# A change to a kernel

A Trainium2 kernel in raw Bass. Each change is traced through the code before it is run; then its result is given, and at the end why.

## The inputs

From the reference program:

~~~python
kernel_name = 'mk_conv_preact_d4_conv_nchw16_e4bbe3'
~~~

The reference program's inputs, by name, type and shape:

~~~text
x: float32 [16, 16, 256, 256]
L0_conv_weight: float32 [16, 16, 3, 3]
L1_conv_W1: float32 [4, 1, 3, 3]
L1_conv_b1: float32 [4]
L1_conv_Wred: float32 [1, 4, 1, 1]
L1_conv_bred: float32 [1]
L1_conv_Wspan: float32 [9, 1, 1, 1]
L1_conv_bspan: float32 [9]
L1_conv_W2: float32 [16, 64, 3, 3]
L1_conv_b2: float32 [16]
L1_conv_Weca: float32 [3]
L2_conv_w: float32 [16]
L2_conv_b: float32 [1]
~~~

## The kernel

This version passes the check below. Parts that the changes do not touch are left out, as marked.

~~~python
from contextlib import ExitStack
import concourse.bass as bass
from concourse import mybir
IMAGES, CHANNELS, SIDE = 16, 16, 256
FEATURES = 4
# ... lines 6 to 11 stand in the diff
P = 128
GROUPS = 4
ROW_N = CHANNELS * PAD
EULER = 2.718281828459045
XSLOTS = 2
WINDOW = 6
WINDOWS = 21
STEPS = (WINDOWS + 1) // 2
PARTS = 4
Y_SLOTS = 4
# ... lines 22 to 28 stand in the diff
TAPS = 6
def window_pairs(s):
    if s == 0:
# ... lines 32 to 41 left out
        for part in range(PARTS):
# ... lines 43 to 47 left out
PASSES, REST = pass_table()
def build(nc, x, consts, n_scr, out):
# ... lines 50 to 54 left out
    with ctx:
        def sb(name, shape):
            return ctx.enter_context(nc.sbuf_tensor(name, shape, f32))
        def sem(name):
            return ctx.enter_context(nc.semaphore(name))
        xt = sb("xt", [P, XSLOTS * BLOCKS, PAD])
        rt = sb("rt", [P, 4, 2, GROUPS * PAD])
        hs = sb("hs", [P, 2 * BLOCK * PAD])
        near_t = sb("near_t", [P, RING_T, PAD])
        near_b = sb("near_b", [P, RING_B + 2, PAD])
        ft = sb("ft", [P, GROUPS, 2, PAD])
# ... lines 66 to 85 stand in the diff
        expo = sb("expo", [P, 2])
        bnx, bn1, bn3 = (sb(n, [P, PAIRS, 6]) for n in ("bnx", "bn1", "bn3"))
        mvh, gsh, tvh = sb("mvh", [P, 2]), sb("gsh", [P, 4]), sb("tvh", [P, 4])
        mvt, gst, tvt = sb("mvt", [P, 2]), sb("gst", [P, 4]), sb("tvt", [P, 4])
        rs = [sb(f"rs{k}", [P, 2]) for k in range(4)]
        nb0 = sb("nb0", [P, 1])
        sv_new, sv = sb("sv_new", [P, 4]), sb("sv", [P, 4])
        msum = sb("msum", [P, UNITS])
        pooled = sb("pooled", [P, 1])
# ... lines 95 to 98 left out
        ad = sb("ad", [P, 2])
# ... lines 100 to 110 left out
        acc = sb("acc", [P, 2 * SIDE])
        dots = sb("dots", [P, BLOCKS])
        osc = sb("osc", [P, BLOCKS])
# ... lines 114 to 130 stand in the diff
        f_summed, ft_made, fb_made = sem("f_summed"), sem("ft_made"), sem("fb_made")
        q_summed, q_made = sem("q_summed"), sem("q_made")
        ab_summed, ab_mult, ti_made = sem("ab_summed"), sem("ab_mult"), sem("ti_made")
        nt_loaded = [sem("near_t_even_loaded"), sem("near_t_odd_loaded")]
        nb_loaded = [sem("near_b_even_loaded"), sem("near_b_odd_loaded")]
        c_summed, c_used = sem("c_summed"), sem("c_used")
        pool_ready, logit_ready, glog_ready, gexp_ready = sem("pool_ready"), sem("logit_ready"), sem("glog_ready"), sem("gexp_ready")
        wl_ready, bias2_ready = sem("wl_ready"), sem("bias2_ready")
        z_summed, z_used = sem("z_summed"), sem("z_used")
        ext_ready, ext_turned, ext_wide, lim_ready = sem("ext_ready"), sem("ext_turned"), sem("ext_wide"), sem("lim_ready")
        coef2_ready, y_summed, y_used, y_added = sem("coef2_ready"), sem("y_summed"), sem("y_used"), sem("y_added")
        gate_ready, x2_made, leaky_made = sem("gate_ready"), sem("x2_made"), sem("leaky_made")
        acc_added, means_read, vs_made = sem("acc_added"), sem("means_read"), sem("vs_made")
# ... lines 144 to 150 stand in the diff
        def windows(d):
            return range(2 * d, min(2 * d + 2, WINDOWS))
        def landed(bottom, t):
            dmas = 0
            for v in range(t % 2, t + 1, 2):
                for s in windows(v % STEPS):
                    dmas += len(window_pairs(s)) + (bottom and s == 0)
            return 16 * dmas
# ... lines 159 to 164 stand in the diff
        def following(i):
            return i + 1 if i + 1 < IMAGES else None
        def before(i):
            return i - 1 if i > 0 else None
        def phases(features, middle, late):
# ... lines 170 to 173 left out
            late(IMAGES - 1)
        def y_pairs(d, part):
            return range(8 * d + 2 * part, 8 * d + 2 * part + 2) if d < 2 else ()
# ... lines 177 to 183 stand in the diff
            for dst, src in loads:
                sp.dma_start(dst, src).then_inc(consts_in, 16)
            def load_x(n, k):
                need(sp, x_loaded[k % X_SEMS], (n * (PAIRS // X_SEMS) + k // X_SEMS) * 32)
                for b in (2 * k, 2 * k + 1):
                    src = x[n:n + 1, :, b * BLOCK:(b + 1) * BLOCK, :]
# ... lines 190 to 208 stand in the diff
                for s in windows(d):
                    for slot, pair in window_pairs(s):
                        need(sp, c_summed, i * UNITS + ((pair - RING_T) // 4 + 1 if pair >= RING_T else 0))
                        sp.dma_start(near_t[:, pair % RING_T, 1:SIDE + 1], ti[slot::4, :, s % 2, :]).then_inc(nt_loaded[t % 2], 16)
# ... lines 213 to 222 stand in the diff
                        near_top(i, d - 1)
                    if t is not None and d in OUT_STEPS:
                        store_out(t, OUT_STEPS[d])
                    if n is not None and d in X_STEPS:
# ... lines 227 to 245 stand in the diff
                load_x(0, k)
# ... lines 247 to 255 stand in the diff
        def _(pool):
            fills = [(zero[:, :], 0.0), (expo[:, :], -0.5), (euler[:, :], EULER), (ft[:, :, :, :], 0.0),
                     (near_t[:, :, :], 0.0), (near_b[:, :, :], 0.0)]
# ... lines 259 to 262 left out
            def rstd(img, k, src):
                pool.wait_ge(var_ready[k], img + 1)
                nc.gpsimd.tensor_tensor(rs[k][:, :], src[:, 2:4], expo[:, :], ALU.pow).then_inc(rstd_ready[k], 1)
            def load_r(i, d):
                t = i * STEPS + d
                need(pool, f_summed, 4 * (t - 1))
                for half in (1, 0):
                    for s in windows(d):
                        for g in range(GROUPS):
                            src = n_scr[half * (SIDE // 2) + WINDOW * s:half * (SIDE // 2) + WINDOW * s + 10, g * GROUPS * PAD:]
# ... lines 273 to 275 left out
            def near_bottom(i, d):
                t = i * STEPS + d
                pool.wait_ge(fb_made, 2 * t + 2)
                for s in windows(d):
                    for slot, pair in window_pairs(s):
                        need(pool, c_summed, i * UNITS + ((pair - RING_B) // 4 + 1 if pair >= RING_B else 0))
                        kept = {0: [RING_B], 1: [1, RING_B + 1]}.get(pair, [pair % RING_B])
                        for at in kept:
                            pool.dma_start(near_b[:, at, 1:SIDE + 1], fb[t % 2][slot::4, :, s % 2, :]).then_inc(nb_loaded[t % 2], 16)
            def add_up(t, k):
                if k == 0:
                    nc.gpsimd.memset(acc[:, :], 0.0).then_inc(acc_added, 1)
                pool.wait_ge(acc_added, t * (PAIRS + 1) + k + 1)
                pool.wait_ge(y_added, t * PAIRS + k + 1)
                nc.gpsimd.tensor_tensor(acc[:, :].rearrange("p (b w) -> p b w", w=SIDE), acc[:, :].rearrange("p (b w) -> p b w", w=SIDE),
# ... lines 291 to 297 stand in the diff
                        load_r(i, d + 1)
                    if t is not None and d < 3:
                        for k in (range(0, 6), range(6, 13), range(13, 16))[d]:
# ... lines 301 to 315 left out
                    add_up(t, k)
                rstd(t, 3, tvt)
            rstd(0, 0, tvh)
# ... lines 319 to 325 stand in the diff
                for m, mat in enumerate(mats):
                    last = nc.tensor.matmul(small[:, 2 * m:2 * m + 2], avg[:, mat, :], mv[:, :], start=True, stop=True)
                last.then_inc(group_ready[k], 1)
            def conv1(i, d, half, turn):
                t = i * STEPS + d
                if turn == 0:
                    pe.wait_ge(r_loaded[half][t % 2], loaded(t))
# ... lines 333 to 336 left out
                for g in range(GROUPS):
                    for a in range(2):
                        row = 32 * (2 * turn + a)
                        last = nc.tensor.matmul(psum[32 * g:32 * g + 32, a, 0:SIDE * n], w1[row:row + 30, kind, :],
# ... lines 341 to 366 left out
            def conv2(i, u, k):
# ... lines 368 to 375 left out
                for s in range(4):
# ... lines 377 to 380 left out
                    at = (2 * v + e + kind) % slots
                    if kind == 1 and v == 31:
                        step = RING_B + e - at
                        last = nc.tensor.matmul(bank[rows:rows + 32, :], w2[:, kind, tap, :], ring[:, at:at + step + 1:step, dx:dx + SIDE],
                                                start=(k == 0), stop=(k == TAPS - 1))
                    elif at + 1 < slots:
                        last = nc.tensor.matmul(bank[rows:rows + 32, :], w2[:, kind, tap, :], ring[:, at:at + 2, dx:dx + SIDE],
                                                start=(k == 0), stop=(k == TAPS - 1))
                    else:
                        for j, slot in enumerate((at, 0)):
                            last = nc.tensor.matmul(bank[rows:rows + 32, SIDE * j:SIDE * (j + 1)], w2[:, kind, tap, :],
                                                    ring[:, slot, dx:dx + SIDE], start=False, stop=(k == TAPS - 1 and j == 1))
                if u == UNITS - 1 and k == TAPS - 2:
                    for d in range(3):
                        nc.tensor.matmul(bank[32:64, SIDE:2 * SIDE], w2[:, 1, 3 + d, :], near_b[:, RING_B, d:d + SIDE], start=False, stop=False)
                        nc.tensor.matmul(bank[96:128, SIDE:2 * SIDE], w2[:, 0, d, :], near_t[:, 0, d:d + SIDE], start=False, stop=False)
# ... lines 397 to 414 stand in the diff
            def second(t, i, d, part):
                if t is not None:
                    for k in y_pairs(d, part):
                        layer2(t, k, 1)
                    if d == 2 and part == 0:
                        pe.wait_ge(y_used, (t + 1) * PAIRS)
# ... lines 421 to 423 left out
                        swap(t)
                    if d == 3 and part == 0:
                        pe.wait_ge(vs_made, t + 1)
# ... lines 427 to 438 stand in the diff
                for d in range(STEPS + 1):
                    if d > 0:
                        spans(i, d - 1, 0)
                    if d < STEPS:
                        conv1(i, d, 1, 0)
# ... lines 444 to 475 stand in the diff
                    need(pe, z_used, (t * PAIRS + k - 1) * 2)
                else:
                    need(pe, y_used, t * PAIRS + k - 1)
# ... lines 479 to 506 stand in the diff
                    pe.wait_ge(ext_wide, t + 1)
                    nc.tensor.matmul(small_t[:, 0:2], ext_r[:, :], ident[0:2, 0:2], start=True, stop=True).then_inc(lim_ready, 1)
            def late(t):
                for k in range(PAIRS):
                    layer2(t, k, 1)
                pe.wait_ge(y_used, (t + 1) * PAIRS)
                groups_y(t)
                swap(t)
            head_groups(0)
            head_bias(0)
# ... lines 517 to 523 stand in the diff
                t = i * STEPS + d
                n = len(windows(d))
                act.wait_ge(f_summed, 4 * t + turn + 3)
                if turn == 0:
                    need(act, ab_summed, 2 * t)
                nc.scalar.activation(ft[:, 2 * turn:2 * turn + 2, 0:n, 1:SIDE + 1],
                                     psum[:, 0:2, 0:SIDE * n].rearrange("p a (s w) -> p a s w", w=SIDE),
                                     ACT.Mish, bias=bcol[:, 3:4]).then_inc(ft_made, 1)
# ... lines 532 to 540 left out
            def reduced(i, d):
# ... lines 542 to 545 left out
                nc.scalar.activation(qt[:, :, 0:n, :], psum[:, 4:8, 0:SIDE * n].rearrange("p g (s w) -> p g s w", w=SIDE),
                                     ACT.Relu, bias=bcol[:, 0:1]).then_inc(q_made, 1)
            def output(i, u):
                act.wait_ge(c_summed, i * UNITS + u + 1)
                nc.scalar.activation(psum[:, 2 + u % 2, :], psum[:, 2 + u % 2, :], ACT.Mish, bias=bcol[:, 2:3],
                                     accum_out=msum[:, u:u + 1]).then_inc(c_used, 1)
            def outputs(i, passes):
# ... lines 553 to 558 stand in the diff
                at = (n % XSLOTS) * BLOCKS
# ... lines 560 to 570 stand in the diff
                                     ACT.Identity, scale=inv[:, :], bias=binv[:, :]).then_inc(y_used, 1)
            def out_half(t):
                act.wait_ge(coef3_ready, t + 1)
                for b in range(HALF, BLOCKS):
                    nc.scalar.activation(blocks(t, b, 1), blocks(t, b, 1), ACT.Identity,
                                         scale=osc[:, b:b + 1], bias=obi[:, b:b + 1]).then_inc(out_made[1], 1)
# ... lines 577 to 583 left out
            def features(t, i, n):
                for d in range(STEPS + 1):
# ... lines 586 to 596 left out
                        top(i, d, 1)
                    second(t, i, d, 3)
# ... lines 599 to 615 stand in the diff
                        nc.scalar.activation(n_stage[:, k % N_SLOTS, :, 1:SIDE + 1], blocks(n, 4 * k, 4),
                                             ACT.Identity, scale=sv_new[:, 2:3], bias=sv_new[:, 3:4]).then_inc(n_made, 1)
# ... lines 618 to 623 left out
        @block.vector
        def _(dve):
# ... lines 626 to 632 stand in the diff
            def link(side, ins):
                linked[side] += 1
                ins.then_inc(chain[side], 1)
                dve.wait_ge(chain[side], linked[side])
            def second_moment(k, src, dst):
                V.tensor_copy(dst[:, 0:1], src[:, 0:1])
                V.scalar_tensor_tensor(out=dst[:, 1:2], in0=src[:, 0:1], scalar=src[:, 0:1], in1=src[:, 1:2],
                                       op0=ALU.mult, op1=ALU.add).then_inc(stat_ready[k], 1)
# ... lines 641 to 643 left out
            def group_rstd(side, img, k, sets):
                small, gs, tv = ((small_h, gsh, tvh), (small_t, gst, tvt))[side]
                dve.wait_ge(group_ready[k], img + 1)
                link(side, V.tensor_copy(gs[:, 0:2 * sets], small[:, 0:2 * sets]))
                for s in range(sets):
                    last = V.scalar_tensor_tensor(out=tv[:, s:s + 1], in0=gs[:, 2 * s:2 * s + 1], scalar=gs[:, 2 * s:2 * s + 1],
                                                  in1=gs[:, 2 * s + 1:2 * s + 2], op0=ALU.mult, op1=ALU.subtract)
                link(side, last)
                V.tensor_scalar(tv[:, 2:2 + sets], tv[:, 0:sets], -1.0, 1e-5, ALU.mult, ALU.add).then_inc(var_ready[k], 1)
                dve.wait_ge(rstd_ready[k], img + 1)
            def inverted(i, d, part):
                t = i * STEPS + d
                n = len(windows(d))
                dst = ti[:, :, 0:n, :]
                src = psum[:, 4:8, 0:SIDE * n].rearrange("p g (s w) -> p g s w", w=SIDE)
                dve.wait_ge(ab_summed, 2 * t + part + 1)
                if part == 0:
# ... lines 661 to 663 left out
                    V.tensor_tensor(dst, src, qt[:, :, 0:n, :], ALU.mult).then_inc(ab_mult, 1)
                else:
                    dve.wait_ge(ab_mult, t + 1)
                    V.tensor_tensor(dst, src, dst, ALU.add).then_inc(ti_made, 1)
            def x_moments(n, k):
                dve.wait_ge(x_loaded[k % X_SEMS], (n * (PAIRS // X_SEMS) + k // X_SEMS + 1) * 32)
                V.bn_stats(bnx[:, k, :], blocks(n, 2 * k, 2)).then_inc(x_stats, 1)
            def head_moments(n):
                aggregate(HEAD, n, x_stats, bnx, mvh[:, :])
# ... lines 673 to 685 stand in the diff
                V.reduce_sum(pooled[:, 0:1], msum[:, :], AX.X).then_inc(pool_ready, 1)
            def tail_gate(t):
                dve.wait_ge(logit_ready, t + 1)
                V.tensor_scalar(glog[:, :], small_t[:, 0:1], -1.0 / PIXELS, None, ALU.mult).then_inc(glog_ready, 1)
# ... lines 690 to 693 left out
                V.tensor_scalar(ad[:, 1:2], gate[:, :], sv[:, 3:4], None, ALU.mult).then_inc(gate_ready, 1)
# ... lines 695 to 703 left out
            def tail_bias(t):
                dve.wait_ge(bias2_ready, t + 1)
                link(TAIL, V.tensor_scalar(nb2[:, :], small_t[:, 4:5], bcol[:, 1:2], None, ALU.add))
            def z_extremes(t, k):
                dve.wait_ge(z_summed, t * PAIRS + k + 1)
                V.tensor_reduce(mnmx[:, 0, k:k + 1], psum[:, 2 + k % 2, :], AX.X, ALU.max).then_inc(z_used, 1)
                V.tensor_reduce(mnmx[:, 1, k:k + 1], psum[:, 2 + k % 2, :], AX.X, ALU.min).then_inc(z_used, 1)
# ... lines 711 to 763 left out
            def y_dots(t, half):
                for b in range(HALF):
                    at = HALF * half + b
                    last = V.scalar_tensor_tensor(out=junk[b].rearrange("p (b w) -> p b w", b=1), in0=blocks(t, at, 1), scalar=gm3[:, 0:1],
# ... lines 768 to 770 left out
            def y_gates(t):
                link(TAIL, V.tensor_scalar(dots[:, :], dots[:, :], 0.0, None, ALU.is_gt))
                V.tensor_scalar(osc[:, :], dots[:, :], rs[3][:, 0:1], 1.0, ALU.mult, ALU.add)
                V.tensor_scalar(obi[:, :], dots[:, :], gm3[:, 2:3], None, ALU.mult).then_inc(coef3_ready, 1)
                dve.wait_ge(coef3_ready, t + 1)
            def out_half(t):
                for b in range(HALF):
                    V.tensor_scalar(blocks(t, b, 1), blocks(t, b, 1), osc[:, b:b + 1], obi[:, b:b + 1],
                                    ALU.mult, ALU.add).then_inc(out_made[0], 1)
            def features(t, i, n):
# ... lines 781 to 786 stand in the diff
                                y_added_up(t, k)
                        if d == 2:
                            y_added_up(t, PAIRS)
                            y_moments(t)
                            y_groups(t)
# ... lines 792 to 798 stand in the diff
                    if t is not None:
                        for part in range(2, 4):
                            for k in y_pairs(d, part):
# ... lines 802 to 808 left out
                    if n is not None:
                        for k in X_STEPS.get(d - 1, ()):
                            x_moments(n, k)
# ... lines 812 to 856 stand in the diff
                for k in range(PAIRS + 1):
                    y_added_up(t, k)
# ... lines 859 to 868 left out
            head_weights(0)
            head_bias(0)
            phases(features, middle, late)
# ... lines 872 to 878 stand in the diff
    w2 = np.zeros((P, 2, TAPS, 32), np.float32)
    bcol = np.zeros((P, 6), np.float32)
    bcol[:, 0] = bred[0]
# ... lines 882 to 896 stand in the diff
    for g in range(GROUPS):
        at = 32 * g
# ... lines 899 to 918 left out
    for e in range(2):
        for par in range(2):
            for r in range(2):
                dy = 2 * e + par - r
                if 0 <= dy < 3:
                    for a in range(4):
                        for g in range(4):
                            for f in range(FEATURES):
                                k = ((a * 4 + f) * 2 + par) * 4 + g
                                for dx in range(3):
                                    top = 4 * a + g
# ... lines 930 to 936 stand in the diff
            for r2 in range(BLOCK):
                for c2 in range(CHANNELS):
                    k, m = 16 * r + ch, 16 * r2 + c2
# ... lines 940 to 956 stand in the diff
    import numpy as np
    import concourse.bacc as bacc
# ... lines 959 to 965 left out
    consts = {}
    for name, a in _weights(*weights).items():
        arrays[name + "_dram"] = a
        consts[name] = nc.dram_tensor(name + "_dram", a.shape, f32, kind="ExternalInput").ap()
    n_scr = nc.dram_tensor("normalised", [SIDE + 2, ROW_N], f32, kind="Internal").ap()
# ... lines 971 to 974 left out
~~~

## The check

Each version is built for the chip and then run in the instruction-level simulator with its race detector on. The run must end, and the outputs must be finite and agree with the reference within bounds. A version can fail by a data race, a semaphore race, a deadlock, NaN or inf, wrong values, a read of memory that it has not written, or a refusal by the build. The simulator fills memory that was never written with NaN and refuses most reads of bytes that still belong to an earlier tile.

## Change 1, to the kernel above

~~~diff
--- before.py
+++ after.py
@@ -6,6 +6,7 @@
 BLOCK = 8
 BLOCKS = SIDE // BLOCK
 HALF = BLOCKS // 2
+GROUP = 8
 PAD = SIDE + 2
 PIXELS = SIDE * SIDE
 PAIRS = BLOCKS // 2
@@ -22,7 +23,7 @@
 X_SEMS = 8
 N_SLOTS = 4
 N_PARTS = 8
-OUT_STEPS = {4: (0, 1, 2), 5: (3, 4, 5), 6: (6, 7)}
+OUT_STEPS = {4: range(0, 11), 5: range(11, 22), 6: range(22, 33)}
 X_STEPS = {7: range(0, 6), 8: range(6, 11), 9: range(11, 16)}
 RING_T, RING_B = 16, 18
 UNITS = 16
@@ -66,20 +67,20 @@
         fb = [sb(f"fb{k}", [P, GROUPS, 2, SIDE]) for k in range(2)]
         ti = sb("ti", [P, GROUPS, 2, SIDE])
         qt = sb("qt", [P, GROUPS, 2, SIDE])
-        halo = [hs[0:96, 0:HALF * SIDE].rearrange("p (b w) -> p b w", w=SIDE),
-                rt[0:96, :, :, :].rearrange("p a h w -> p (a h w)")[:, 0:HALF * SIDE].rearrange("p (b w) -> p b w", w=SIDE)]
         n_stage = hs[:, :].rearrange("p (a b w) -> p a b w", a=N_SLOTS, w=PAD)
         yt = hs[:, 0:512 * Y_SLOTS].rearrange("p (a w) -> p a w", w=512)
         junk = [hs[:, SIDE * k:SIDE * (k + 1)] for k in range(16)]
-        w0 = sb("w0", [P, 4, P])
-        w0s = sb("w0s", [P, 4, P])
+        w0 = sb("w0", [P, 6, 32])
+        w0s = sb("w0s", [P, 6, 32])
+        same = sb("same", [P, 6, 32])
+        first = sb("first", [32, PAD])
         w1 = sb("w1", [P, 3, 32])
         wq = sb("wq", [P, 32])
         wab = sb("wab", [P, 2, 2, 3, 32])
         w2 = sb("w2", [P, 2, TAPS, 32])
         wl = sb("wl", [P, P])
         wls = sb("wls", [P, P])
-        avg = sb("avg", [P, 5, P])
+        avg = sb("avg", [P, 4, P])
         ident = sb("ident", [P, P])
         bcol = sb("bcol", [P, 6])
         zero = sb("zero", [P, 129])
@@ -114,17 +115,17 @@
         obi = sb("obi", [P, BLOCKS])
         gm3 = sb("gm3", [P, 4])
         psum = ctx.enter_context(nc.psum_tensor("psum", [P, 8, 512], f32))
-        small_h, small_t, small_y = psum[:, 1, :], psum[:, 5, :], psum[:, 3, 256:]
+        small_h, small_t, small_y = psum[:, 1, :], psum[:, 0, :], psum[:, 3, 256:]
         consts_in, borders_in, const_made = sem("consts_in"), sem("borders_in"), sem("const_made")
         x_loaded = [sem(f"x_{k}_loaded") for k in range(X_SEMS)]
         x_wrapped = sem("x_wrapped")
-        halo_loaded = [sem("halo_top_loaded"), sem("halo_bottom_loaded")]
+        first_kept = sem("first_kept")
         chain = [sem("chain_head"), sem("chain_tail")]
         x_stats, x1_stats, x3_stats = sem("x_stats"), sem("x1_stats"), sem("x3_stats")
         stat_ready, group_ready, var_ready, rstd_ready = (
             [sem(f"{n}_{k}") for k in range(4)] for n in ("stat_ready", "group_ready", "var_ready", "rstd_ready"))
         w0_ready, bias0_ready, nb0_ready = sem("w0_ready"), sem("bias0_ready"), sem("nb0_ready")
-        l0_summed, l0_used = sem("l0_summed"), sem("l0_used")
+        l0_begun, l0_summed, l0_used = sem("l0_begun"), sem("l0_summed"), sem("l0_used")
         n_coef, n_made = sem("n_coef"), sem("n_made")
         n_stored = [sem(f"n_{k}_stored") for k in range(N_SLOTS)]
         r_loaded = [[sem(f"r_{h}_{k}_loaded") for k in range(2)] for h in ("top", "bottom")]
@@ -144,7 +145,7 @@
         swap_summed, coef3_ready, out_stored = sem("swap_summed"), sem("coef3_ready"), sem("out_stored")
         out_made = [sem("out_top_made"), sem("out_bottom_made")]
         MADE = 6
-        HALO_DMAS, OUT_DMAS, R_DMAS = 9, 8, 4
+        OUT_DMAS, R_DMAS = 33, 4
         def need(eng, on, value):
             if value > 0:
                 eng.wait_ge(on, value)
@@ -159,6 +160,27 @@
         LANDED = [[landed(bottom, t) for t in range(IMAGES * STEPS)] for bottom in (False, True)]
         def loaded(t):
             return 16 * R_DMAS * sum(len(windows(v % STEPS)) for v in range(t % 2, t + 1, 2))
+        def landed_n(img, k):
+            dmas = [sum(len(n_parts(j, p)) for p in range(4)) for j in range(N_PARTS)]
+            place = range(k % N_SLOTS, N_PARTS, N_SLOTS)
+            return 16 * (img * sum(dmas[j] for j in place) + sum(dmas[j] for j in place if j <= k))
+        def n_parts(k, p):
+            row = 64 * (k // 2) + 16 * p + 8 * (k % 2) + 1
+            if k == N_PARTS - 1 and p == 3:
+                return [(0, 32, 0, 3, row), (0, 16, 3, 1, row + 6), (16, 16, 3, 1, 0)]
+            return [(0, 32, 0, 4, row)]
+        def out_parts():
+            parts = []
+            for g in range(4):
+                for p in range(4):
+                    for r in range(2):
+                        at, row = 32 * p + 16 * r, 64 * g + 16 * p + r + 1
+                        if (g, p, r) == (3, 3, 1):
+                            parts += [(at, 8 * g, 7, row), (at, 8 * g + 7, 1, 0)]
+                        else:
+                            parts += [(at, 8 * g, 8, row)]
+            return parts
+        OUT_PARTS = out_parts()
         def blocks(img, b, n):
             at = (img % XSLOTS) * BLOCKS + b
             return xt[:, at:at + n, 1:SIDE + 1]
@@ -177,7 +199,7 @@
         block = ctx.enter_context(nc.Block())
         @block.sync
         def _(sp):
-            loads = [(w0[:, :, :], consts["w0"]), (w1[:, :, :], consts["w1"]), (wq[:, :], consts["wq"]),
+            loads = [(w0[:, :, :], consts["w0"]), (same[:, :, :], consts["same"]), (w1[:, :, :], consts["w1"]), (wq[:, :], consts["wq"]),
                      (wab[:, :, :, :, :], consts["wab"]), (w2[:, :, :, :], consts["w2"]),
                      (wl[:, :], consts["wl"]), (avg[:, :, :], consts["avg"]), (ident[:, :], consts["ident"]),
                      (bcol[:, :], consts["bcol"])]
@@ -190,19 +212,6 @@
                     sp.dma_start(xt[:, (n % XSLOTS) * BLOCKS + b, 1:SIDE + 1],
                                  bass.AP(src.tensor, src.offset, [[SIDE, BLOCK], [PIXELS, CHANNELS], [1, SIDE]])
                                  ).then_inc(x_loaded[k % X_SEMS], 16)
-            def load_halo(n, half):
-                b0 = (n % XSLOTS) * BLOCKS + half * HALF
-                wrap = (n % XSLOTS) * BLOCKS + (1 - half) * (BLOCKS - 1)
-                for dx in range(3):
-                    up, down = 32 * dx, 32 * dx + 16
-                    last, first, cols = xt[112:128, :, :], xt[0:16, :, :], slice(dx, dx + SIDE)
-                    if half == 0:
-                        parts = [(up, 1, last, b0, HALF - 1), (up, 0, last, wrap, 1), (down, 0, first, b0 + 1, HALF)]
-                    else:
-                        parts = [(up, 0, last, b0 - 1, HALF), (down, 0, first, b0 + 1, HALF - 1), (down, HALF - 1, first, wrap, 1)]
-                    for at, b, rows, src, n_blocks in parts:
-                        sp.dma_start(halo[half][at:at + 16, b:b + n_blocks, :],
-                                     rows[:, src:src + n_blocks, cols]).then_inc(halo_loaded[half], 16)
             def near_top(i, d):
                 t = i * STEPS + d
                 sp.wait_ge(ti_made, t + 1)
@@ -213,10 +222,12 @@
             def store_out(t, rows):
                 for half in range(2):
                     sp.wait_ge(out_made[half], (t + 1) * HALF)
-                for r in rows:
-                    at = (t % XSLOTS) * BLOCKS
-                    sp.dma_start(out[t:t + 1, :, r:SIDE:BLOCK, :].rearrange("a c b w -> (a c) b w"),
-                                 xt[16 * r:16 * r + 16, at:at + BLOCKS, 1:SIDE + 1]).then_inc(out_stored, 16)
+                for k in rows:
+                    lane, b, n, row = OUT_PARTS[k]
+                    at = (t % XSLOTS) * BLOCKS + b
+                    dst = out[t:t + 1, :, row:, :]
+                    sp.dma_start(bass.AP(dst.tensor, dst.offset, [[PIXELS, CHANNELS], [2 * SIDE, n], [1, SIDE]]),
+                                 xt[lane:lane + CHANNELS, at:at + n, 1:SIDE + 1]).then_inc(out_stored, 16)
             def features(t, i, n):
                 for d in range(STEPS + 1):
                     if d > 0:
@@ -227,19 +238,16 @@
                         need(sp, out_stored, i * OUT_DMAS * 16)
                         for k in X_STEPS[d]:
                             load_x(n, k)
-                    if n is not None and d == STEPS:
-                        sp.wait_ge(x_wrapped, (n + 1) * 2)
-                        load_halo(n, 0)
-                if n is not None:
-                    sp.wait_ge(f_summed, (i + 1) * STEPS * 4)
-                    load_halo(n, 1)
             def middle(t, n):
                 if n is not None:
                     for k in range(N_PARTS):
                         sp.wait_ge(n_made, n * (N_PARTS + N_SLOTS) + (2 * k + 2 if k < N_SLOTS else N_SLOTS + k + 1))
-                        sp.dma_start(n_scr[4 * BLOCK * k + 1:4 * BLOCK * (k + 1) + 1, :]
-                                     .rearrange("(b r) (c w) -> (r c) b w", r=BLOCK, c=CHANNELS),
-                                     n_stage[:, k % N_SLOTS, :, :]).then_inc(n_stored[k % N_SLOTS], 16)
+                        for p in range(4):
+                            for lane, lanes, b, chunks, row in n_parts(k, p):
+                                dst = n_scr[row + 1:row + 2, :]
+                                sp.dma_start(bass.AP(dst.tensor, dst.offset, [[PAD, lanes], [2 * ROW_N, chunks], [1, PAD]]),
+                                             n_stage[32 * p + lane:32 * p + lane + lanes, k % N_SLOTS, b:b + chunks, :]
+                                             ).then_inc(n_stored[k % N_SLOTS], 16)
             def late(t):
                 store_out(t, range(OUT_DMAS))
             for k in range(PAIRS):
@@ -247,9 +255,6 @@
             sp.wait_ge(const_made, MADE)
             for row in (0, SIDE + 1):
                 sp.dma_start(n_scr[row, :].rearrange("(p w) -> p w", w=129), zero[0:ROW_N // 129, :]).then_inc(borders_in, 16)
-            sp.wait_ge(x_wrapped, 2)
-            load_halo(0, 0)
-            load_halo(0, 1)
             phases(features, middle, late)
             sp.wait_ge(out_stored, IMAGES * OUT_DMAS * 16)
         @block.gpsimd
@@ -291,7 +296,7 @@
                                         blocks(t, 2 * k, 2), ALU.add).then_inc(acc_added, 1)
             def features(t, i, n):
                 for k in range(N_SLOTS):
-                    pool.wait_ge(n_stored[k], (i + 1) * 16 * N_PARTS // N_SLOTS)
+                    pool.wait_ge(n_stored[k], landed_n(i, N_PARTS - N_SLOTS + k))
                 load_r(i, 0)
                 for d in range(STEPS):
                     if d + 1 < STEPS:
@@ -319,7 +324,7 @@
             phases(features, middle, late)
         @block.tensor
         def _(pe):
-            pe.wait_ge(consts_in, 144)
+            pe.wait_ge(consts_in, 160)
             pe.wait_ge(const_made, MADE)
             def group_stats(img, k, small, mv, mats):
                 pe.wait_ge(stat_ready[k], img + 1)
@@ -397,18 +402,17 @@
                 if k == TAPS - 1:
                     last.then_inc(c_summed, 1)
             def head_groups(n):
-                if n is not None:
-                    group_stats(n, 0, small_h, mvh, (0, 1))
+                group_stats(n, 0, small_h, mvh, (0,))
             def head_bias(n):
-                if n is not None:
-                    pe.wait_ge(w0_ready, (n + 1) * 4)
-                    for k in range(3):
-                        nc.tensor.matmul(small_h[:, 8:9], w0s[:, k, :], gsh[:, 0:1], start=(k == 0), stop=False)
-                    nc.tensor.matmul(small_h[:, 8:9], w0s[0:96, 3, :], gsh[0:96, 2:3], start=False, stop=True).then_inc(bias0_ready, 1)
+                pe.wait_ge(w0_ready, n + 1)
+                for c in range(4):
+                    for k in range(6):
+                        last = nc.tensor.matmul(small_h[32 * c:32 * c + 32, 8:9], w0s[0:32, k, :], gsh[0:32, 0:1], start=(k == 0), stop=(k == 5))
+                last.then_inc(bias0_ready, 1)
             def tail_logit(t):
                 pe.wait_ge(ti_made, (t + 1) * STEPS)
                 pe.wait_ge(pool_ready, t + 1)
-                nc.tensor.matmul(small_t[:, 0:1], avg[:, 4, :], pooled[:, 0:1], start=True, stop=True).then_inc(logit_ready, 1)
+                nc.tensor.matmul(small_t[:, 0:1], avg[:, 3, :], pooled[:, 0:1], start=True, stop=True).then_inc(logit_ready, 1)
             def tail_bias(t):
                 pe.wait_ge(wl_ready, (t + 1) * 2)
                 nc.tensor.matmul(small_t[:, 4:5], wl[:, :], ab[:, 1:2], start=True, stop=True).then_inc(bias2_ready, 1)
@@ -427,12 +431,12 @@
                 for u, k in PASSES[d, part]:
                     conv2(i, u, k)
             def groups_y(t):
-                group_stats(t, 3, small_y, mvt, (0, 2))
+                group_stats(t, 3, small_y, mvt, (0, 1))
             def swap(t):
                 pe.wait_ge(means_read, t + 1)
                 pe.wait_ge(acc_added, (t + 1) * (PAIRS + 1))
-                nc.tensor.matmul(psum[:, 3, 0:SIDE], avg[:, 3, :], acc[:, 0:SIDE], start=True, stop=False)
-                nc.tensor.matmul(psum[:, 3, 0:SIDE], avg[:, 3, :], acc[:, SIDE:2 * SIDE], start=False, stop=True).then_inc(swap_summed, 1)
+                nc.tensor.matmul(psum[:, 3, 0:SIDE], avg[:, 2, :], acc[:, 0:SIDE], start=True, stop=False)
+                nc.tensor.matmul(psum[:, 3, 0:SIDE], avg[:, 2, :], acc[:, SIDE:2 * SIDE], start=False, stop=True).then_inc(swap_summed, 1)
             def features(t, i, n):
                 if t is not None:
                     pe.wait_ge(coef2_ready, t + 1)
@@ -444,32 +448,45 @@
                     second(t, i, d, 0)
                     if d < STEPS:
                         conv1(i, d, 1, 1)
+                    elif n is not None:
+                        head_groups(n)
                     second(t, i, d, 1)
                     if d > 0:
                         spans(i, d - 1, 1)
                     if d < STEPS:
                         conv1(i, d, 0, 0)
+                    elif n is not None:
+                        head_bias(n)
                     second(t, i, d, 2)
                     if d < STEPS:
                         reduce(i, d)
                         conv1(i, d, 0, 1)
                     second(t, i, d, 3)
-                head_groups(n)
-                head_bias(n)
-            def layer0(n, q):
-                if q == 0:
-                    pe.wait_ge(halo_loaded[0], (n + 1) * HALO_DMAS * 16)
-                if q == 1:
-                    pe.wait_ge(nb0_ready, n + 1)
-                if q == HALF // 2:
-                    pe.wait_ge(halo_loaded[1], (n + 1) * HALO_DMAS * 16)
-                need(pe, l0_used, n * PAIRS + q - 1)
-                at = (n % XSLOTS) * BLOCKS + 2 * q
-                for k in range(3):
-                    nc.tensor.matmul(psum[:, q % 2, :], w0s[:, k, :], xt[:, at:at + 2, k:k + SIDE], start=(k == 0), stop=False)
-                b = 2 * q % HALF
-                nc.tensor.matmul(psum[:, q % 2, :], w0s[0:96, 3, :], halo[2 * q // HALF][:, b:b + 2, :],
-                                 start=False, stop=True).then_inc(l0_summed, 1)
+            def layer0(n, g, part):
+                if g == 0 and part == 0:
+                    need(pe, ti_made, n * STEPS)
+                    pe.wait_ge(w0_ready, n + 1)
+                    pe.wait_ge(x_wrapped, (n + 1) * 2)
+                if g == 3 and part == 1:
+                    pe.wait_ge(first_kept, n + 1)
+                if part == 0:
+                    need(pe, l0_used, (n * 4 + g) * 2)
+                else:
+                    pe.wait_ge(l0_begun, n * 4 + g + 1)
+                for dx in range(3):
+                    for p in range(4):
+                        for c in range(4):
+                            at = (n % XSLOTS) * BLOCKS + GROUP * g + 2 * p + (part and c == 3)
+                            row = 32 * ((c + part) % 4)
+                            weight = w0s[row:row + 32, 3 * part + dx, :]
+                            dst = psum[32 * p:32 * p + 32, 4 + c, :]
+                            begin, end = part == 0 and dx == 0, part == 1 and dx == 2
+                            if part and (g, p, c) == (3, 3, 3):
+                                nc.tensor.matmul(dst[:, 0:SIDE], weight, xt[row:row + 32, at, dx:dx + SIDE], start=begin, stop=end)
+                                last = nc.tensor.matmul(dst[:, SIDE:2 * SIDE], weight, first[:, dx:dx + SIDE], start=begin, stop=end)
+                            else:
+                                last = nc.tensor.matmul(dst, weight, xt[row:row + 32, at:at + 2, dx:dx + SIDE], start=begin, stop=end)
+                last.then_inc((l0_begun, l0_summed)[part], 1)
             def layer2(t, k, again):
                 if not again:
                     pe.wait_ge(x2_made, t * PAIRS + k + 1)
@@ -479,28 +496,27 @@
                 nc.tensor.matmul(psum[:, 2 + k % 2, :], wls[:, :], blocks(t, 2 * k, 2),
                                  start=True, stop=True).then_inc((z_summed, y_summed)[again], 1)
             def middle(t, n):
-                for q in range(PAIRS):
+                for g in range(4):
                     if n is not None:
-                        layer0(n, q)
+                        layer0(n, g, 0)
+                    if t is not None and g == 3:
+                        group_stats(t, 2, small_t, mvt, (0,))
+                    if n is not None:
+                        layer0(n, g, 1)
                     if t is not None:
-                        if q == 0:
-                            for u, k in REST:
+                        if g < 2:
+                            for u, k in REST[g * len(REST) // 2:(g + 1) * len(REST) // 2]:
                                 conv2(t, u, k)
-                        if q == 2:
+                        if g == 2:
                             tail_logit(t)
-                        if q == 3:
-                            group_stats(t, 2, small_t, mvt, (0,))
-                        if q == 5:
-                            tail_bias(t)
-                        if q >= 6:
-                            layer2(t, q - 6, 0)
                 if t is not None:
-                    layer2(t, 10, 0)
-                    layer2(t, 11, 0)
+                    tail_bias(t)
+                    layer2(t, 0, 0)
+                    layer2(t, 1, 0)
                 if n is not None:
                     group_stats(n, 1, small_h, mvh, (0,))
                 if t is not None:
-                    for k in range(12, PAIRS):
+                    for k in range(2, PAIRS):
                         layer2(t, k, 0)
                     pe.wait_ge(ext_ready, t + 1)
                     nc.tensor.transpose(small_t[0:2, 8:8 + P], ext[:, :], ident[:, :]).then_inc(ext_turned, 1)
@@ -517,7 +533,7 @@
             phases(features, middle, late)
         @block.scalar
         def _(act):
-            act.wait_ge(consts_in, 144)
+            act.wait_ge(consts_in, 160)
             act.wait_ge(const_made, MADE)
             nc.scalar.preload_act_table_set("mish")
             def top(i, d, turn):
@@ -553,6 +569,15 @@
                 for u, k in passes:
                     if k == TAPS - 1:
                         output(i, u)
+            def l0_evicted(n, g):
+                act.wait_ge(l0_summed, n * 4 + g + 1)
+                if g == 0:
+                    act.wait_ge(nb0_ready, n + 1)
+                at = (n % XSLOTS) * BLOCKS + GROUP * g
+                for c in (0, 2):
+                    dst = xt[:, at:at + GROUP, 1:SIDE + 1].rearrange("p (j c) w -> p c j w", c=4)
+                    nc.scalar.activation(dst[:, c:c + 2, :, :], psum[:, 4 + c:6 + c, :].rearrange("p c (j w) -> p c j w", w=SIDE),
+                                         ACT.Identity, bias=nb0[:, :]).then_inc(l0_used, 1)
             def wrap(n):
                 for u in range(X_SEMS):
                     act.wait_ge(x_loaded[u], (n + 1) * (PAIRS // X_SEMS) * 32)
@@ -560,11 +585,14 @@
                 b = slice(at, at + BLOCKS)
                 nc.scalar.activation(xt[:, b, 0:1], xt[:, b, SIDE:SIDE + 1], ACT.Copy).then_inc(x_wrapped, 1)
                 nc.scalar.activation(xt[:, b, SIDE + 1:SIDE + 2], xt[:, b, 1:2], ACT.Copy).then_inc(x_wrapped, 1)
+                act.wait_ge(x_wrapped, (n + 1) * 2)
+                need(act, l0_summed, n * 4)
+                nc.scalar.activation(first[:, :], xt[0:32, at, :], ACT.Copy).then_inc(first_kept, 1)
             def y_evicted(t, k):
                 if k == 0:
                     act.wait_ge(coef2_ready, t + 1)
                     for j in range(N_SLOTS):
-                        act.wait_ge(n_stored[j], min(t + 2, IMAGES) * 16 * N_PARTS // N_SLOTS)
+                        act.wait_ge(n_stored[j], landed_n(min(t + 1, IMAGES - 1), N_PARTS - N_SLOTS + j))
                 act.wait_ge(y_summed, t * PAIRS + k + 1)
                 need(act, y_added, t * PAIRS + k + 1 - Y_SLOTS)
                 nc.scalar.activation(yt[:, k % Y_SLOTS, :], psum[:, 2 + k % 2, :],
@@ -599,17 +627,22 @@
                     if n is not None and d == STEPS - 1:
                         wrap(n)
             def middle(t, n):
-                if t is not None:
-                    outputs(t, REST)
-                    act.wait_ge(gate_ready, t + 1)
-                    for k in range(PAIRS):
-                        nc.scalar.activation(blocks(t, 2 * k, 2), blocks(t, 2 * k, 2),
-                                             ACT.Identity, scale=ad[:, 0:1], bias=ad[:, 1:2]).then_inc(x2_made, 1)
+                for g in range(4):
+                    if n is not None:
+                        l0_evicted(n, g)
+                    if t is not None:
+                        if g < 2:
+                            outputs(t, REST[g * len(REST) // 2:(g + 1) * len(REST) // 2])
+                        if g == 2:
+                            act.wait_ge(gate_ready, t + 1)
+                        for k in ((), (), range(0, 6), range(6, PAIRS))[g]:
+                            nc.scalar.activation(blocks(t, 2 * k, 2), blocks(t, 2 * k, 2),
+                                                 ACT.Identity, scale=ad[:, 0:1], bias=ad[:, 1:2]).then_inc(x2_made, 1)
                 if n is not None:
                     act.wait_ge(n_coef, n + 1)
                     for k in range(N_PARTS):
                         if k >= N_SLOTS:
-                            act.wait_ge(n_stored[k % N_SLOTS], (n * (N_PARTS // N_SLOTS) + k // N_SLOTS) * 16)
+                            act.wait_ge(n_stored[k % N_SLOTS], landed_n(n, k - N_SLOTS))
                         else:
                             nc.scalar.activation(n_stage[:, k, :, 0:PAD:PAD - 1], zero[:, 0:8].rearrange("p (b w) -> p b w", w=2),
                                                  ACT.Copy).then_inc(n_made, 1)
@@ -626,7 +659,7 @@
             V = nc.vector
             V.memset(tvh[:, :], 1.0)
             V.memset(tvt[:, :], 1.0)
-            dve.wait_ge(consts_in, 144)
+            dve.wait_ge(consts_in, 160)
             dve.wait_ge(const_made, MADE)
             linked = [0, 0]
             HEAD, TAIL = 0, 1
@@ -673,13 +706,13 @@
                 V.scalar_tensor_tensor(out=mvh[:, 1:2], in0=mvh[:, 0:1], scalar=mvh[:, 0:1], in1=mvh[:, 1:2],
                                        op0=ALU.mult, op1=ALU.add).then_inc(stat_ready[0], 1)
             def head_weights(n):
-                group_rstd(HEAD, n, 0, 2)
-                for k in range(3):
-                    V.tensor_scalar(w0s[:, k, :], w0[:, k, :], rs[0][:, 0:1], None, ALU.mult).then_inc(w0_ready, 1)
-                V.tensor_scalar(w0s[:, 3, :], w0[:, 3, :], rs[0][:, 1:2], None, ALU.mult).then_inc(w0_ready, 1)
+                group_rstd(HEAD, n, 0, 1)
+                V.scalar_tensor_tensor(out=w0s[:, :, :], in0=w0[:, :, :], scalar=rs[0][:, 0:1], in1=same[:, :, :],
+                                       op0=ALU.mult, op1=ALU.add).then_inc(w0_ready, 1)
             def head_bias(n):
                 dve.wait_ge(bias0_ready, n + 1)
-                V.tensor_scalar(nb0[:, :], small_h[:, 8:9], -1.0, None, ALU.mult).then_inc(nb0_ready, 1)
+                V.scalar_tensor_tensor(out=nb0[:, :], in0=small_h[:, 8:9], scalar=-1.0, in1=gsh[:, 0:1],
+                                       op0=ALU.mult, op1=ALU.add).then_inc(nb0_ready, 1)
             def tail_pool(t):
                 link(TAIL, V.tensor_copy(sv[:, :], sv_new[:, :]))
                 dve.wait_ge(c_used, (t + 1) * UNITS)
@@ -781,6 +814,8 @@
                 for d in range(STEPS + 1):
                     if d > 0:
                         inverted(i, d - 1, 0)
+                    if n is not None and d == STEPS:
+                        head_weights(n)
                     if t is not None:
                         for part in range(2):
                             for k in y_pairs(d, part):
@@ -792,7 +827,7 @@
                         if d == 3:
                             if i is not None:
                                 for k in range(N_SLOTS):
-                                    dve.wait_ge(n_stored[k], (i + 1) * 16 * N_PARTS // N_SLOTS)
+                                    dve.wait_ge(n_stored[k], landed_n(i, N_PARTS - N_SLOTS + k))
                             y_dots(t, 0)
                     if d > 0:
                         inverted(i, d - 1, 1)
@@ -812,45 +847,35 @@
                         if d == STEPS - 1:
                             head_moments(n)
                 if n is not None:
-                    head_weights(n)
                     head_bias(n)
+            def l0_moments(n, g):
+                for k in range(4 * g, 4 * g + 4):
+                    dve.wait_ge(l0_used, (n * 4 + g + 1) * 2)
+                    V.bn_stats(bn1[:, k, :], blocks(n, 2 * k, 2)).then_inc(x1_stats, 1)
             def middle(t, n):
-                for q in range(PAIRS):
+                for g in range(4):
                     if n is not None:
-                        dve.wait_ge(l0_summed, n * PAIRS + q + 1)
-                        if q == 0:
-                            dve.wait_ge(nb0_ready, n + 1)
-                            dve.wait_ge(halo_loaded[1], (n + 1) * HALO_DMAS * 16)
-                        V.scalar_tensor_tensor(out=blocks(n, 2 * q, 2), in0=psum[:, q % 2, :].rearrange("p (b w) -> p b w", w=SIDE),
-                                               scalar=nb0[:, :], in1=blocks(n, 2 * q, 2),
-                                               op0=ALU.add, op1=ALU.add).then_inc(l0_used, 1)
+                        l0_moments(n, g)
                     if t is not None:
-                        if q == 1:
+                        if g == 1:
                             tail_pool(t)
-                        if q == 2:
                             tail_gate(t)
-                        if q == 4:
+                        if g == 2:
                             tail_weights(t)
-                        if q == 5:
-                            tail_bias(t)
-                        if q >= 6:
-                            z_extremes(t, q - 6)
-                    if n is not None:
-                        dve.wait_ge(l0_used, n * PAIRS + q + 1)
-                        V.bn_stats(bn1[:, q, :], blocks(n, 2 * q, 2)).then_inc(x1_stats, 1)
                 if n is not None:
                     aggregate(HEAD, n, x1_stats, bn1, sv_new[:, 0:2])
                     second_moment(1, sv_new, mvh)
                 if t is not None:
-                    z_extremes(t, 10)
-                    z_extremes(t, 11)
+                    tail_bias(t)
+                    z_extremes(t, 0)
+                    z_extremes(t, 1)
                 if n is not None:
                     group_rstd(HEAD, n, 1, 1)
                     V.tensor_copy(sv_new[:, 2:3], rs[1][:, 0:1])
                     V.scalar_tensor_tensor(out=sv_new[:, 3:4], in0=gsh[:, 0:1], scalar=-1.0, in1=rs[1][:, 0:1],
                                            op0=ALU.mult, op1=ALU.mult).then_inc(n_coef, 1)
                 if t is not None:
-                    for k in range(12, PAIRS):
+                    for k in range(2, PAIRS):
                         z_extremes(t, k)
                     limits(t)
             def late(t):
@@ -872,7 +897,8 @@
 def _weights(L0, W1, b1, Wred, bred, Wspan, bspan, W2, b2, Weca, w, b):
     import numpy as np
     c = {}
-    w0 = np.zeros((P, 4, P), np.float32)
+    w0 = np.zeros((P, 6, 32), np.float32)
+    same = np.zeros((P, 6, 32), np.float32)
     w1 = np.zeros((P, 3, 32), np.float32)
     wq = np.zeros((P, 32), np.float32)
     wab = np.zeros((P, 2, 2, 3, 32), np.float32)
@@ -882,15 +908,18 @@
     bcol[:, 1] = b[0]
     for r in range(BLOCK):
         bcol[16 * r:16 * r + 16, 2] = b2
-        for dy in range(3):
-            k = r + dy - 1
-            for dx in range(3):
-                taps = L0[:, :, 2 - dy, 2 - dx].T
-                if 0 <= k < BLOCK:
-                    w0[16 * k:16 * k + 16, dx, 16 * r:16 * r + 16] = taps
-                else:
-                    side = 0 if k < 0 else 16
-                    w0[32 * dx + side:32 * dx + side + 16, 3, 16 * r:16 * r + 16] = taps
+    for row in range(0, P, 32):
+        for part in range(2):
+            for r_in in range(2):
+                for r_out in range(2):
+                    dy = 2 * part + r_in - r_out
+                    if not 0 <= dy < 3:
+                        continue
+                    for dx in range(3):
+                        at, to = row + 16 * r_in, 16 * r_out
+                        w0[at:at + 16, 3 * part + dx, to:to + 16] = L0[:, :, 2 - dy, 2 - dx].T
+                        if dy == 1 and dx == 1:
+                            same[at:at + 16, 3 * part + dx, to:to + 16] = np.eye(CHANNELS)
     def paired(f, l, last):
         slot, par = divmod(l - 1 if last else l + 1, 2)
         return 8 * f + 4 * par + slot
@@ -930,7 +959,7 @@
                                     w2[k, 0, 3 * e + dx, 16 * r:16 * r + 16] = W2[:, 4 * top + f, dy, dx]
                                     bottom = (4 * g + a - 1) % CHANNELS
                                     w2[k, 1, 3 * e + dx, 16 * r:16 * r + 16] = W2[:, 4 * bottom + f, dy, dx]
-    avg = np.zeros((P, 5, P), np.float32)
+    avg = np.zeros((P, 4, P), np.float32)
     wl = np.zeros((P, P), np.float32)
     for r in range(BLOCK):
         for ch in range(CHANNELS):
@@ -940,17 +969,14 @@
                     if ch // 2 == c2 // 2:
                         avg[k, 0, m] = 1 / 16
                     if ch // 2 == ((c2 + 8) % 16) // 2:
-                        avg[k, 2, m] = 1 / 16
+                        avg[k, 1, m] = 1 / 16
                     if ch == (c2 + 8) % 16:
-                        avg[k, 3, m] = 1.0
+                        avg[k, 2, m] = 1.0
                     if abs(ch - c2) <= 1:
-                        avg[k, 4, m] = Weca[ch - c2 + 1]
+                        avg[k, 3, m] = Weca[ch - c2 + 1]
                     if r == r2:
                         wl[k, m] = w[(ch - c2) % 16]
-            for m in range(96):
-                if ch // 2 == (m % 16) // 2:
-                    avg[16 * r + ch, 1, m] = 1 / 16
-    return {"w0": w0, "w1": w1, "wq": wq, "wab": wab, "w2": w2, "wl": wl, "avg": avg,
+    return {"w0": w0, "same": same, "w1": w1, "wq": wq, "wab": wab, "w2": w2, "wl": wl, "avg": avg,
             "ident": np.eye(P, dtype=np.float32), "bcol": bcol}
 def kernel(x, L0_conv_weight, L1_conv_W1, L1_conv_b1, L1_conv_Wred, L1_conv_bred, L1_conv_Wspan, L1_conv_bspan,
            L1_conv_W2, L1_conv_b2, L1_conv_Weca, L2_conv_w, L2_conv_b):
~~~

### Trace

1. The diff in order.
 - Constants: GROUP = 8; OUT_STEPS covers 33 stores.
 - Buffers: `halo` goes; `w0`, `w0s`, `same` are [P,6,32]; `first` is [32,PAD]; `avg` has 4 matrices.
 - PSUM: `small_t` moves from bank 5 to bank 0.
 - Semaphores: `halo_loaded` goes; `first_kept` and `l0_begun` come; OUT_DMAS = 33.
 - Helpers: `landed_n`, `n_parts`, `out_parts`.
 - SP: a tenth constant, no halo loads, new `out` and `n_scr` patterns.
 - Pool: `n_stored` thresholds.
 - PE: `head_groups` and `head_bias` move into d == STEPS; `layer0` works by group and part in banks 4-7; `middle` is reordered.
 - ACT: `l0_evicted`, the `first` copy, new `middle`.
 - DVE: fused `head_weights`, new `head_bias`, `l0_moments`, new `middle`.
 - Weights: `w0`, `same`, renumbered `avg`.

2. Constants. `loads` holds w0, same, w1, wq, wab, w2, wl, avg, ident, bcol: ten DMAs, 160. PE, ACT and DVE wait 160. `avg` users are 0 and 1 (groups), 2 (swap), 3 (logit), matching `_weights`. SBUF shrinks: w0 and w0s drop from 1024 to 384 floats, while same and first add 450. These close.

3. Layer 0 arithmetic. In part 0, dy = r_in - r_out gives r_out 0 dy 0 and 1, and r_out 1 dy 0. In part 1, dy = 2 + r_in - r_out gives r_out 0 dy 2, and r_out 1 dy 1 and 2. All three taps appear once, with output centred one row later. `same` stands at dy = dx = 1, so the residual comes from the matmul. Is it then shifted by the bias? `small_h[:,8]` holds rstd·W·mean + mean, and `nb0` = -that + `gsh[:,0]`, which leaves -rstd·W·mean. Correct. `rs[0]` column 1 is no longer read.

4. Row map. Bank 4+c, quadrant p, half j holds input block 8g+2p+j, rows 2c+r+1, so image row 64g+16p+8j+2c+r+1. The eviction rearranges "(j c)", so the destination block is 8g+4j+c. `n_parts` at k = 2g+j starts at row 64g+16p+8j+1 with step 2 per chunk; 32 lanes at step PAD cover two rows, since ROW_N = 16·PAD. Last case k=7, p=3: base 249, chunks 249..254, then lanes 0-15 at 255 and lanes 16-31 at row 0. `out_parts` gives 31 plain entries and two for (3,3,1): 33; rows 242..254, then 0. The maps agree.

5. In-place overwriting. Does evicting group g destroy input for g+1? Part 1, c=3 reads blocks 8g+2p+1 and +2, reaching 8g+8, a block not yet evicted. Eviction g waits `l0_summed` n*4+g+1. Only g=3, p=3 needs block 32, which is old block 0; it reads `first` instead. `first` is copied in `wrap` after `x_wrapped`, and PE waits `first_kept` n+1. Its row tile is (3+1)%4 = 0, so partitions 0-31 match. Overwriting `first` for the next image waits `l0_summed` n*4. Block 0 is read by that copy on ACT and overwritten later on ACT, whose queue the Trainium skill calls strict FIFO. The image's columns 0 and 257 are not evicted into.

6. PSUM row tiles. The Trainium skill says different row tiles may not write one bank at once. Part 0 sends row tile c to bank 4+c; part 1 sends tile (c+1)%4 to the same bank. Part 1 waits `l0_begun` on the last part-0 matmul, and the skill says matmuls complete in program order, so this closes. The next group's part 0 waits `l0_used` (n*4+g)*2: 2, 4, 6 for image 0, matching two evictions per group. Each quadrant's first matmul has start=True; two-column halves of the split case have start=False on bits already set.

7. Bank handover. Banks 4-7 were last read by `inverted`; `need(pe, ti_made, n*STEPS)` covers image n-1. Back to `reduce`: PE has passed `group_stats(n,1)`, which follows `x1_stats`, which follows all `l0_used`. Bank 0 as `small_t`: layer0 or `tail_logit` waits `ti_made` first, so the features' readers are finished; the next conv1 follows `coef2_ready`. Bank 1: can `head_groups`, now before spans part 1, meet ACT's last `top` read? Spans part 0 precedes it on PE. `inverted` part 0 consumes all four groups, so that part must use all four groups of `ft`, which both `top` calls make. The wait lines of `spans` are left out; the shape of the data points to completion of both reads.

8. `n_stored` counts. Per k the DMAs are 4, and 6 for k=7. Slot 3 gives 64 after k=3 and 160 after k=7; `landed_n(1,3)` = 16·(10+4) = 224. Slots 0-2 give 64, 128, 192. Store k waits `n_made`, and for k of 4 and above that ACT write waits store k-4 in full, so within an image no later DMA fills an earlier threshold. `out_stored` uses i·33·16, with everything issued before the wait at d=7. Closed.

9. Removed halo waits. SP also loses its `f_summed` wait. Could the new `n_scr` stores overtake the previous image's r loads? `n_made` follows `n_coef`, which follows layer 0 and so PE's last conv1, which waited `r_loaded`. The order survives. `hs` no longer has a halo reader.

10. Middle, run for t and n. PE g0 sums; ACT evicts after `nb0_ready`, then outputs the first half of REST. PE splits REST with the same slices. In g1 ACT finishes all outputs, so DVE `tail_pool` passes. DVE `tail_gate` waits for PE's `tail_logit` at g2, after layer0(2); that needs only eviction 1. ACT evicts 2 before waiting `gate_ready`. PE at g3 needs eviction 2, done; then `group_stats(t,2)` follows the gate and feeds DVE `tail_weights`. Eviction 3 precedes the remaining x2 work, which the later `layer2` calls wait for. DVE issues `second_moment(1)` before `tail_bias`, while PE issues `tail_bias` and layer2(0), (1) without needing it. No cycle.

11. End of features. DVE runs `inverted` part 0, then `head_weights`, waiting on PE `head_groups` and Pool's rstd. PE needs `ab_mult` for spans part 1, already issued. Could Pool stall in `near_bottom(i,10)` on `c_summed`? It needs at most (64-18)//4+1 = 12 units, whose inputs arrive about two steps earlier; PE is blocked at `head_bias` only after part 1. PASSES and Pool's call order are left out, so this is not fully closed, though no printed line contradicts it. `w0s`, `nb0` and `gsh` rewrites follow `l0_used`, which DVE has waited on.

12. Weighing. Operands are legal: the eviction reads two banks with p and three free dimensions, like the existing `ft` activation, and bias matmuls have K=32 at row 0 with quadrant outputs. The riskiest new access is the second row tile accumulating into banks 4-7; `pe.wait_ge(l0_begun, n * 4 + g + 1)` closes it. Remaining doubt lies with the moved `head_groups` and its unseen neighbours. The forecast is a pass.

Verdict before the run: it passes the check (chance of passing: 82 in 100).

### Result

The version failed with a data race.

~~~text
RaceCondition: Single-core race (core 0)
WRITE(xt) without proper synchronization with prior op READ(xt) which is Activation instruction #3, but this WRITE is only synchronized with Activation instructions through #2.
Prior Instruction I-54846 : ACT Activation wait:S[x_wrapped]>=2 out=[dt.float32@first_set:[[258, 32], [1, 258]]] in=[dt.float32@xt_set:[[16512, 32], [1, 258]], 0, 1, 0] func=ActivationFunctionType.Copy  update:S[first_kept]++1
Current Instruction I-54849 : ACT Activation wait:S[nb0_ready]>=1 out=[dt.float32@xt_set+1:[[16512, 128], [258, 2], [1032, 2], [1, 256]]] in=[dt.float32@psum_set+2048:[[4096, 128], [1, 1024]], dt.float32@nb0_set:[[1, 128], [1, 1]], 1, 0] func=ActivationFunctionType.Identity  update:S[l0_used]++1
~~~

## Trying a fix

The current instruction is the first half-eviction of `l0_evicted`, which writes `xt` and updates `l0_used`. The prior one is Activation #3, the copy in `wrap` that reads `xt[0:32, at, :]` into `first`. Activations #1 and #2 are the border copies; `act.wait_ge(x_wrapped, (n + 1) * 2)` covers them alone. The change brought the copy and moved the overwriting to ACT. Step 5 let queue order settle the pair, but in-order issue is no completion. PE's wait for `first_kept` comes only at group 3, part 1, after eviction 0. The write needs the copy's own completion: `first_kept` at n+1, waited on by ACT before group 0's eviction. PE's wait stays, for reading `first`. Placed there, the wait also covers the later groups; no other printed pair shows the slip.

~~~diff
--- before.py
+++ after.py
@@ -574,4 +574,5 @@
                 if g == 0:
                     act.wait_ge(nb0_ready, n + 1)
+                    act.wait_ge(first_kept, n + 1)
                 at = (n % XSLOTS) * BLOCKS + GROUP * g
                 for c in (0, 2):
~~~

The copy for image n raises `first_kept` to n+1 earlier on ACT's queue, so the wait cannot deadlock and the eviction follows the read. The next increment comes after both ACT's and PE's waits, so no semaphore race arises. No buffer or threshold changes. The remaining risk is a second fault hidden behind this early one, chiefly around the moved `head_groups` and the left-out waits of `spans`. A pass is likely. Chance of passing: 80 in 100.

The patched version stopped with an error in the simulator.

~~~text
RuntimeError: I-10966: start=False matmul into psum outside an open accumulation group in that PSUM bank (none started, already stopped, or the data belongs to another group): missing start=True?
~~~

### A second try, on top of the first

The race on `xt` is no longer reported: the first cause held, and a later fault now shows. The message gives neither row nor bank, so the place is read from the code. In `layer0` at (g, p, c) = (3, 3, 3), part 1, dx 2, `end` is True. The 256-column matmul on `dst[:, 0:SIDE]` stops the group in bank 7's last quadrant; the one on `dst[:, SIDE:2 * SIDE]` follows with start=False, already stopped. Dx 0 and 1 leave the group open. Group 3 comes after eviction 0, where the race stood. Step 6 checked the halves' start alone; the change's `stop=end` on the first half is the slip. Only the second half may stop, as `conv2` does with `j == 1`. The other printed groups stop on their last matmul.

~~~diff
--- before.py
+++ after.py
@@ -483,5 +483,5 @@
                             begin, end = part == 0 and dx == 0, part == 1 and dx == 2
                             if part and (g, p, c) == (3, 3, 3):
-                                nc.tensor.matmul(dst[:, 0:SIDE], weight, xt[row:row + 32, at, dx:dx + SIDE], start=begin, stop=end)
+                                nc.tensor.matmul(dst[:, 0:SIDE], weight, xt[row:row + 32, at, dx:dx + SIDE], start=begin, stop=False)
                                 last = nc.tensor.matmul(dst[:, SIDE:2 * SIDE], weight, first[:, dx:dx + SIDE], start=begin, stop=end)
                             else:
~~~

The first half now leaves the group open, so the second half accumulates inside it and stops it, the form `conv2` already uses for its wrapped ring slot. The full-width part 0 matmul opened all 512 columns. Waits, counts and sums stay as they were. What lies after layer 0 of the first image has not yet run, notably the moved `head_groups` and `small_t` in bank 0; that remains the risk, though a pass is likely. Chance of passing: 80 in 100.

The patched version passed the check.

The pass confirms the two lines together: eviction waits for `first_kept`, and the split group stops once. The hunks ran in sequence; no run tested the `stop=False` line alone, and the patched version was not run on a chip. The patch removes both reported faults and gives up no part of the change; ACT only finishes its copy before eviction 0. The second line alters only the stop flag, so it meets the simulator's rule and should change nothing on a chip. The second message did not name the place; the pass after that one line bears it out.

## Why change 1 failed

The first run's message gives the deciding rule: between two ScalarE instructions such as these, a write needs the earlier read's completion, even on one engine. Before the change the saved border rows were DMA copies into `halo`, and DVE did the overwriting. PE's wait on `halo_loaded[0]` reached it through `l0_summed`, and its own `dve.wait_ge(halo_loaded[1], (n + 1) * HALO_DMAS * 16)` covered the other half.

The second run's message gives the other rule, the simulator's: a start=False matmul such as these needs a group still open, so of the matmuls here that share a group only the last may stop it. Before the change each `layer0` group ended in one halo matmul with `stop=True`.

Chip harm is open and not run. The ScalarE queue is strict FIFO, and the overwrite also waits behind group 0's matmuls, so damage seems unlikely. But the Trainium skill's VectorE page shows same-engine order failing for read-after-write, while the pair here is a write after a read; its PSUM page gives `last_mm` no observable effect, so an early stop should leave the sums unchanged.

The trace in hindsight. Step 5 found the exact pair and closed it wrongly: "Block 0 is read by that copy on ACT and overwritten later on ACT, whose queue the Trainium skill calls strict FIFO." Queue order was taken as completion order.

The printed code argues against that. `wrap` itself puts `act.wait_ge(x_wrapped, (n + 1) * 2)` between ACT operations that touch the same block, and `add_up` waits on `acc_added`, which its own engine's earlier operations raise. Step 5 checked PE's wait for `first_kept` and the eviction's wait for `l0_summed`, but never whether the eviction is ordered after the copy's completion.

Step 6 looked at the split case and asked about start alone. Following `end` through both halves would have shown the stop given twice in one quadrant.

Step 12 ranked the second row tile in banks 4-7 as the riskiest access; the `l0_begun` wait that closes it was sound, and the patched version keeps it. The recounted totals in steps 2, 4 and 8 hold: 160 for the constants, 33 stores, and 64, 160 and 224 for slot 3.

To carry over. When a change saves a copy of a buffer before a compute instruction overwrites it in place, check that the first overwrite is ordered after the copy's completion, by its own wait, an explicit drain or a chain of waits, even when copy and overwrite run on the same engine; a wait by the copy's reader that comes after that overwrite does not cover it. When the last matmul of an accumulation group is split by columns, check that only its last piece stops the group.
